# A change to a kernel

A Trainium2 kernel in raw Bass. Each change is traced through the code before it is run; then its result is given, and at the end why.

## The inputs

The reference program's inputs, by name, type and shape:

~~~text
x: float32 [32, 64, 256]
ctx_2048: float32 [32, 64, 256]
mask_BxS2_bf1: bool [32, 64]
L0_xattn_ln1_w: float32 [256]
L0_xattn_ln1_b: float32 [256]
L0_xattn_q_w: float32 [256, 256]
L0_xattn_q_b: float32 [256]
L0_xattn_k_w: float32 [256, 256]
L0_xattn_k_b: float32 [256]
L0_xattn_v_w: float32 [256, 256]
L0_xattn_v_b: float32 [256]
L0_xattn_cproj_w: float32 [256, 256]
L0_xattn_cproj_b: float32 [256]
L0_xattn_ln2_w: float32 [256]
L0_xattn_ln2_b: float32 [256]
L0_xattn_fc_w: float32 [256, 1024]
L0_xattn_fc_b: float32 [1024]
L0_xattn_proj_w: float32 [1024, 256]
L0_xattn_proj_b: float32 [256]
~~~

## The kernel

This version passes the check below. Parts that the changes do not touch are left out, as marked.

~~~python
from contextlib import ExitStack
import numpy as np
import concourse.bass as bass
from concourse import mybir
F32 = mybir.dt.float32
F32R = mybir.dt.float32r
BF16 = mybir.dt.bfloat16
U8 = mybir.dt.uint8
ALU = mybir.AluOpType
ACT = mybir.ActivationFunctionType
AX = mybir.AxisListType
P = 128
B, S, D, H = 32, 64, 256, 16
HD = D // H
INNER = 4 * D
N = B * S
KC = D // P
MB = INNER // P
GT = 256
TT = GT // P
G = N // GT
# ... lines 22 to 24 left out
SCALE = 1.0 / float(np.sqrt(np.float32(HD)))
MASKED = -(2.0 ** 100)
PARTS = 3
Q_SLOTS = (0, 0, 0, 1, 1, 2)
K_SLOTS = (0, 1, 2, 0, 1, 0)
MASK_ROW = HD * len(Q_SLOTS)
# ... lines 31 to 37 stand in the diff
    return (h % 8) * 2 + h // 8
class Group:
    def __init__(self, j, c):
        self.j, self.c = j, c
        self.slot = c % 2
    def count(self, per_group, k=0):
        const = per_group * self.c + k
        if isinstance(self.j, int):
            return 2 * per_group * self.j + const
        return self.j * (2 * per_group) + const
    def loads(self, per_load, before=0):
        const = per_load * (self.c // 2 + 1 - before)
        if isinstance(self.j, int):
            return per_load * self.j + const
        return self.j * per_load + const
    def start(self):
        return self.count(GT)
def wait(eng, sem, value):
    if isinstance(value, int) and value <= 0:
        return
    eng.wait_ge(sem, value)
def build(nc, x, ctx_t, mask, cols, cproj_b, proj_b, q_w, k_w, v_w, cproj_w, fc_w, proj_w, out):
# ... lines 60 to 62 left out
    out_rows = out.rearrange("(t p) d -> p t d", p=P)
    with ExitStack() as stack:
# ... lines 65 to 71 left out
        w_raw = {n: sb(f"w_raw_{n}", [P, KC, D]) for n in names}
        w_hi = {n: sb(f"w_hi_{n}", [P, KC, D], F32R) for n in names}
        w_lo = {n: sb(f"w_lo_{n}", [P, KC, D], F32R) for n in names}
        fc_raw = sb("fc_raw", [P, KC, INNER])
        fc_hi = sb("fc_hi", [P, KC, INNER], F32R)
        fc_lo = sb("fc_lo", [P, KC, INNER], F32R)
        proj_raw = sb("proj_raw", [P, MB, D])
        proj_hi = sb("proj_hi", [P, MB, D], F32R)
        proj_lo = sb("proj_lo", [P, MB, D], F32R)
        col = sb("col", [P, N_COLS])
        q_bias = sb("q_bias", [P, KC])
        fc_bias = sb("fc_bias", [P, MB])
# ... lines 84 to 97 left out
        ctx_in = [sb(f"ctx_in{s}", [P, KC, GT]) for s in range(2)]
        ctx_hi = sb("ctx_hi", [P, KC, GT], F32R)
        ctx_lo = sb("ctx_lo", [P, KC, GT], F32R)
# ... lines 101 to 109 left out
        q_stack = [sb(f"q_stack{s}", [P, H, GT], BF16) for s in range(2)]
        k_stack = [sb(f"k_stack{s}", [P, H, GT], BF16) for s in range(2)]
# ... lines 112 to 123 left out
        hb = [sb(f"hb{s}", [P, TT, D]) for s in range(2)]
# ... lines 125 to 132 left out
        g_hi = sb("g_hi", [P, MB, GT], F32R)
        g_lo = sb("g_lo", [P, MB, GT], F32R)
# ... lines 135 to 139 left out
        bank5 = psum("bank5", [P, 2, 256])
        bank6 = psum("bank6", [P, 2, 256])
        bank7 = psum("bank7", [P, 2, KC, P])
        n_t_ps = bank4[0:PARTS * H, 0, 0:P]
        fc_bank = [bank4, bank5, bank4, bank5]
        w_loaded = {n: sem(f"w_loaded_{n}") for n in ("q", "k", "v", "c", "fc", "proj")}
# ... lines 146 to 150 left out
        q_stacked = [sem(f"q_stacked{s}") for s in range(2)]
        k_stacked = [sem(f"k_stacked{s}") for s in range(2)]
        stored = [sem(f"stored{s}") for s in range(2)]
        idents_zeroed = sem("idents_zeroed")
        idents_ready = sem("idents_ready")
# ... lines 156 to 158 left out
        stacks_set = [sem(f"stacks_set{s}") for s in range(2)]
        v_zeroed = sem("v_zeroed")
        mask_ready = sem("mask_ready")
        vb_repeated = sem("vb_repeated")
        w_high = sem("w_high")
        w_split = sem("w_split")
        bias_summed = sem("bias_summed")
        bias_ready = sem("bias_ready")
# ... lines 167 to 174 left out
        projected = sem("projected")
        z2_turned = sem("z2_turned")
        fc_made = sem("fc_made")
        mlp_made = sem("mlp_made")
# ... lines 179 to 182 left out
        v_even_kept = sem("v_even_kept")
# ... lines 184 to 188 left out
        gelued = sem("gelued")
# ... lines 190 to 205 left out
        v_odd_kept = sem("v_odd_kept")
# ... lines 207 to 211 left out
        g_split = sem("g_split")
        y_made = sem("y_made")
        ctx_high = sem("ctx_high")
        ctx_split = sem("ctx_split")
        rs1_made = sem("rs1_made")
        rs2_made = sem("rs2_made")
        xb_made = sem("xb_made")
        hb_made = sem("hb_made")
        k_third = sem("k_third")
# ... lines 221 to 231 stand in the diff
            for i in range(1, first):
                step(Group(0, i + 1), Group(0, i), Group(0, i - 1))
            if LOOPED:
                with eng.Fori(0, (last - first + 1) // 2) as j:
                    for c in range(2):
                        step(Group(j, c + first + 1), Group(j, c + first), Group(j, c + first - 1))
            else:
                for i in range(first, last + 1):
                    step(Group(0, i + 1), Group(0, i), Group(0, i - 1))
            for i in range(last + 1, G + 1):
                step(Group(0, i + 1) if i + 1 < G else None, Group(0, i) if i < G else None, Group(0, i - 1))
        @block.sync
        def _(sp):
            def stack_up(g, name, slots, stacks, stacked, made):
                for k in range(PARTS):
                    sp.wait_ge(made[k], g.count(1, 1))
                    for n in range(len(slots)):
                        if slots[n] == k:
                            sp.dma_start(stacks[g.slot][HD * n:HD * (n + 1), :, :]
                                         .rearrange("r (h m) t -> r h (m t)", m=KC),
                                         part[name, k][:].rearrange("p m t -> p (m t)")) \
                              .then_inc(stacked[g.slot], 16)
            def stack_mask(g):
                sp.dma_start(k_stack[g.slot][MASK_ROW:MASK_ROW + 1, :, :],
                             mask_row[0:1, bass.ds(g.start(), GT)].unsqueeze(1).broadcast_to([1, H, GT])) \
                  .then_inc(k_stacked[g.slot], 16)
            def stack_k(g):
                stack_up(g, "k", K_SLOTS, k_stack, k_stacked, (k_lead, k_second, k_third))
            def stack_q(g):
# ... lines 261 to 267 stand in the diff
            def step(a, b, c, ahead=True):
                if a is not None:
                    if c is None:
                        sp.wait_ge(stacks_set[1], 2)
                    wait(sp, shifted, a.count(4, -4))
                    stack_mask(a)
                    stack_k(a)
                    stack_q(a)
# ... lines 276 to 284 stand in the diff
                sp.dma_start(x_in[g.slot][:], x_rows[:, bass.ds(g.count(TT), TT), :]).then_inc(x_loaded[g.slot], 16)
            def load_ctx(g):
                wait(sp, ctx_split, g.count(1, -1))
                sp.dma_start(ctx_in[g.slot][:],
                             ctx_v[:, :, bass.ds(g.start(), GT)]).then_inc(ctx_loaded[g.slot], 16)
            def load_w(name, dst, w):
                sp.dma_start(dst[:], w.rearrange("(k p) n -> p k n", p=P)).then_inc(w_loaded[name], 16)
            load_ctx(Group(0, 0))
            load_w("k", w_raw["k"], k_w)
            load_x(Group(0, 0))
            load_w("v", w_raw["v"], v_w)
            sp.dma_start(col[:], cols[:, :]).then_inc(col_loaded, 16)
            load_w("q", w_raw["q"], q_w)
            sp.dma_start(mask_u8[:], mask.rearrange("(a n) -> a n", a=1)).then_inc(mask_loaded, 16)
            load_w("c", w_raw["c"], cproj_w)
            sp.dma_start(cb_rows[:], cproj_b.rearrange("(a n) -> a n", a=1).broadcast_to([P, D])).then_inc(rows_loaded, 16)
            load_w("fc", fc_raw, fc_w)
            sp.dma_start(pb_rows[:], proj_b.rearrange("(a n) -> a n", a=1).broadcast_to([P, D])).then_inc(rows_loaded, 16)
            load_ctx(Group(0, 1))
            load_x(Group(0, 1))
            load_w("proj", proj_raw, proj_w)
            first_step(Group(0, 0))
            step(Group(0, 1), Group(0, 0), None)
            if LOOPED:
                with sp.Fori(0, (G - 4) // 2) as j:
                    for c in range(2):
                        step(Group(j, c + 2), Group(j, c + 1), Group(j, c))
            else:
# ... lines 313 to 321 stand in the diff
            gp.memset(ident[:], 0.0).then_inc(idents_zeroed, 1)
            gp.memset(ident_b[:], 0.0).then_inc(idents_zeroed, 1)
            gp.memset(power[:], -0.5)
            pool.wait_ge(idents_zeroed, 2)
            for t in (ident, ident_b):
                gp.affine_select(out=t[:], in_=t[:], compare_op=ALU.not_equal, fill=1.0, base=0,
                                 pattern=[[-1, P]], channel_multiplier=1).then_inc(idents_ready, 1)
# ... lines 329 to 335 left out
            def rest_of_ctx(a):
                pool.wait_ge(ctx_loaded[a.slot], a.loads(16))
                wait(pool, v_made, a.count(1))
                pool.wait_ge(ctx_high, a.count(1, 1))
                gp.tensor_tensor(ctx_lo[:], ctx_in[a.slot][:], ctx_hi[:].bitcast(F32),
                                 ALU.subtract).then_inc(ctx_split, 1)
# ... lines 342 to 345 left out
            def x_and_bias(a):
                pool.wait_ge(x_loaded[a.slot], a.loads(16))
                wait(pool, hid_made, a.count(2, -2))
# ... lines 349 to 355 stand in the diff
                    gp.memset(v_bd[s][:], 0.0).then_inc(v_zeroed, 1)
                third(a, "k", k_second, k_stacked, 16 * LOADS_K, k_third)
                pool.wait_ge(bias_ready, 2)
                x_and_bias(a)
                third(a, "q", q_second, q_stacked, 16 * LOADS_Q, q_third)
                set_select()
            def step(a, b, c):
# ... lines 363 to 369 stand in the diff
                    third(a, "k", k_second, k_stacked, 16 * LOADS_K, k_third)
                    x_and_bias(a)
                if b is not None:
                    rest_of_o(b, 0)
                if a is not None:
                    third(a, "q", q_second, q_stacked, 16 * LOADS_Q, q_third)
                if b is not None:
# ... lines 377 to 382 stand in the diff
                if not (isinstance(g.j, int) and g.c == 0):
                    wait(pool, stacked[before.slot], before.loads(per_load))
                gp.tensor_tensor(part[n, 2][:], rest[n][:], part[n, 1][:], ALU.subtract).then_inc(made, 1)
            def row_scale(g, p):
                pool.wait_ge(var2_made, g.count(2, p + 1))
                gp.tensor_tensor(rs2[:, p:p + 1], ve2[:, p:p + 1], power[:, 0:1], ALU.pow).then_inc(rs2_made, 1)
            def keep_hidden(g, p):
                pool.wait_ge(hid_made, g.count(2, p + 1))
                if p == 0:
                    wait(pool, y_made, g.count(1, -1))
                gp.tensor_tensor(hb[g.slot][:, p, :], hid[:, p, :], pb_rows[:], ALU.add).then_inc(hb_made, 1)
            def rest_of_o(g, p):
                pool.wait_ge(o_high, g.count(2, p + 1))
                wait(pool, projected, g.count(2, p))
                gp.tensor_tensor(o_lo[:], o[:], o_hi[:].bitcast(F32), ALU.subtract).then_inc(o_split, 1)
            run_steps(pool, first_step, step)
        @block.scalar
        def _(act):
# ... lines 401 to 403 left out
            def lead(g, n, made, bank, bias, stacked, per_load, first):
                act.wait_ge(made, g.count(1, 1))
                before = Group(g.j, g.c - 1)
                if not (isinstance(g.j, int) and g.c == 0):
                    wait(act, stacked[before.slot], before.loads(per_load))
# ... lines 409 to 429 left out
            def chunk(g, m):
# ... lines 431 to 434 left out
                last.then_inc(gelued, 1)
            def high(dst, src, count):
                sc.copy(dst[:], src[:]).then_inc(count, 1)
            def high_of_ctx(a):
                act.wait_ge(ctx_loaded[a.slot], a.loads(16))
                wait(act, v_made, a.count(1))
                high(ctx_hi, ctx_in[a.slot], ctx_high)
            def keep_even_v(a, zeroed=False):
                act.wait_ge(v_made, a.count(1, 1))
                if zeroed:
                    act.wait_ge(v_zeroed, 2)
                wait(act, weighed, a.count(2, -2))
                for par in range(2):
                    last = sc.copy(
                        v_bd[a.slot][S * par:S * par + S, :, :, par, :]
                        .rearrange("p (t b) h d -> p t b h d", b=2)[:, :, 0, :, :],
                        bank6[0:S, :, :].rearrange("p t (h w d) -> p t h w d", w=2, d=HD)[:, :, :, par, :])
                last.then_inc(v_even_kept, 1)
            def high_of_z(a):
                act.wait_ge(z_turned, a.count(1, 1))
                wait(act, q_made, a.count(1))
                high(z_hi, bank1, z_high)
            def lead_k(a):
                lead(a, "k", k_made, bank0, col[:, COLS["k_b"]:COLS["k_b"] + KC], k_stacked, 16 * LOADS_K, k_lead)
            def lead_q(a):
                lead(a, "q", q_made, bank1, q_bias, q_stacked, 16 * LOADS_Q, q_lead)
            def first_step(a):
# ... lines 462 to 482 stand in the diff
                for k in range(KC):
                    w2 = col[:, COLS["ln2_w"] + k:COLS["ln2_w"] + k + 1]
                    sc.activation(fc_hi[:, k, :], fc_raw[:, k, :], ACT.Copy, scale=w2).then_inc(w_high, 1)
                act.wait_ge(idents_ready, 2)
            def step(a, b, c):
# ... lines 488 to 492 left out
                    lead_k(a)
                if b is not None:
                    keep_maxima(b, 0)
# ... lines 496 to 505 stand in the diff
                    act.wait_ge(z2_turned, c.count(1, 1))
                    wait(act, fc_made, c.count(4))
                    high(z2_hi, bank0, z2_high)
                if b is not None:
                    exp(b, 1)
# ... lines 511 to 516 stand in the diff
                    o_lead(b, 0)
                if c is not None:
                    if c.c == 0 and isinstance(c.j, int):
                        act.wait_ge(bias_ready, 3)
# ... lines 521 to 527 left out
                if b is not None and c is None:
                    act.wait_ge(w_loaded["proj"], 16)
# ... lines 530 to 532 left out
        def _(dve):
            ve = nc.vector
            def rest_of_w(name, count):
                dve.wait_ge(w_high, count)
                ve.tensor_tensor(w_lo[name][:], w_raw[name][:], w_hi[name][:].bitcast(F32),
                                 ALU.subtract).then_inc(w_split, 1)
            def carry_wait():
                ve.memset(wait_carrier[:], 0.0)
            def maxima(g, p):
                dve.wait_ge(scored, g.count(2, p + 1))
                ve.reduce_max(mx[:], scores[:, :, :].rearrange("p s (h k) -> p (s h) k", k=S),
                              AX.X).then_inc(maxed, 1)
                dve.wait_ge(maxed, g.count(2, p + 1))
                wait(dve, n_turned, g.count(2, p))
                ve.tensor_scalar(n_parts[:, 0, :], mx[:], -1.0, None, ALU.mult).then_inc(n_lead, 1)
                dve.wait_ge(n_lead, g.count(2, p + 1))
                ve.scalar_tensor_tensor(n_rest[:], mx[:], -1.0, n_parts[:, 0, :],
                                        ALU.mult, ALU.subtract).then_inc(n_left, 1)
                dve.wait_ge(n_left, g.count(2, p + 1))
                ve.tensor_copy(n_parts[:, 1, :], n_rest[:]).then_inc(n_second, 1)
                dve.wait_ge(n_second, g.count(2, p + 1))
                ve.tensor_tensor(n_parts[:, 2, :], n_rest[:], n_parts[:, 1, :], ALU.subtract).then_inc(n_split, 1)
            def hidden(g, p):
                bank = (bank1, bank5)[p]
                dve.wait_ge(projected, g.count(2, p + 1))
                dve.wait_ge(xb_made, g.count(1, 1))
                wait(dve, hb_made, g.count(2, p - 1))
                ve.tensor_tensor(hid[:, p, :], bank[:, 0, :], xb[g.slot][:, p, :], ALU.add).then_inc(hid_made, 1)
                dve.wait_ge(hid_made, g.count(2, p + 1))
                ve.bn_stats(st2[:, p, :], hid[:, p, :]).then_inc(st2_made, 1)
                dve.wait_ge(st2_made, g.count(2, p + 1))
                carry_wait()
                ve.bn_aggr(mv2[:, p, :], st2[:, p, :]).then_inc(mv2_made, 1)
                dve.wait_ge(mv2_made, g.count(2, p + 1))
                ve.tensor_scalar(ve2[:, p:p + 1], mv2[:, p, 1:2], EPS, None, ALU.add).then_inc(var2_made, 1)
            def normal2(g, p):
                dve.wait_ge(rs2_made, g.count(2, p + 1))
                wait(dve, z2_turned, g.count(1))
                ve.tensor_scalar(z2[:, p, :], hid[:, p, :], mv2[:, p, 0:1], rs2[:, p:p + 1],
                                 ALU.subtract, ALU.mult).then_inc(z2_made, 1)
            def left(g, n, lead, bank, bias, second, rest_made):
                dve.wait_ge(lead, g.count(1, 1))
                wait(dve, second, g.count(1))
                for m in range(KC):
                    last = ve.scalar_tensor_tensor(rest[n][:, m, :], bank[:, m, :], bias[:, m:m + 1],
                                                   part[n, 0][:, m, :], ALU.add, ALU.subtract)
                last.then_inc(rest_made, 1)
            def outputs(g, p):
                dve.wait_ge(weighed, g.count(2, p + 1))
                ve.reciprocal(recip[:], bank7[:, 1, :, :]).then_inc(recip_made, 1)
                dve.wait_ge(recip_made, g.count(2, p + 1))
                wait(dve, o_split, g.count(2, p))
                ve.tensor_tensor(o[:], bank7[:, 0, :, :], recip[:], ALU.mult).then_inc(o_made, 1)
            def parts_of(g, m):
                dve.wait_ge(gelued, g.count(4, m + 1))
                wait(dve, mlp_made, g.count(1))
                ve.tensor_copy(g_hi[:, 2 * m:2 * m + 2, :], gelu[:, 2 * m:2 * m + 2, :]).then_inc(g_high, 1)
# ... lines 590 to 600 stand in the diff
                    last = ve.bn_aggr(mv1[:, t, :], st1[:, t, :])
                last.then_inc(mv1_made, 1)
                dve.wait_ge(mv1_made, a.count(1, 1))
                ve.tensor_scalar(ve1[:], mv1[:, :, 1], EPS, None, ALU.add).then_inc(var1_made, 1)
            def normal1(a):
                dve.wait_ge(rs1_made, a.count(1, 1))
                wait(dve, z_turned, a.count(1))
                for t in range(TT):
                    last = ve.tensor_scalar(z[:, t, :], x_in[a.slot][:, t, :], mv1[:, t, 0:1], rs1[:, t:t + 1],
                                            ALU.subtract, ALU.mult)
                last.then_inc(z_made, 1)
            def left_k(a):
                left(a, "k", k_lead, bank0, col[:, COLS["k_b"]:COLS["k_b"] + KC], k_third, k_left)
            def left_q(a):
                left(a, "q", q_lead, bank1, q_bias, q_third, q_left)
            def keep_odd_v(a):
                dve.wait_ge(v_made, a.count(1, 1))
                wait(dve, weighed, a.count(2, -2))
                for par in range(2):
                    last = ve.tensor_copy(
                        v_bd[a.slot][S * par:S * par + S, :, :, par, :]
                        .rearrange("p (t b) h d -> p t b h d", b=2)[:, :, 1, :, :],
                        bank6[S:P, :, :].rearrange("p t (h w d) -> p t h w d", w=2, d=HD)[:, :, :, par, :])
                last.then_inc(v_odd_kept, 1)
            def rest_of_z(a):
                dve.wait_ge(z_high, a.count(1, 1))
                wait(dve, q_made, a.count(1))
# ... lines 628 to 635 stand in the diff
                ve.memset(ones_bd[:], 0.0).then_inc(ones_zeroed, 1)
                dve.wait_ge(ones_zeroed, 1)
# ... lines 638 to 700 stand in the diff
                    parts_of(c, 1)
                if b is not None:
                    outputs(b, 1)
                if c is not None:
                    parts_of(c, 2)
                    parts_of(c, 3)
# ... lines 707 to 721 stand in the diff
            mm = nc.tensor.matmul
            def three_pass(out_ap, a_hi, a_lo, b_hi, b_lo, first, last):
                mm(out_ap, a_hi, b_hi, start=first, stop=False, skip_group_check=True)
                mm(out_ap, a_lo, b_hi, start=False, stop=False, skip_group_check=True)
                return mm(out_ap, a_hi, b_lo, start=False, stop=last, skip_group_check=True)
            def by_feature(bank, name, r_hi, r_lo):
                for m in range(KC):
                    cols_m = slice(P * m, P * m + P)
                    for k in range(KC):
                        last = three_pass(bank[:, m, :], w_hi[name][:, k, cols_m], w_lo[name][:, k, cols_m],
# ... lines 732 to 738 left out
            def score(g, p):
                wait(pe, exped, g.count(4, 2 * p))
                q, k = q_stack[g.slot], k_stack[g.slot]
                for h in range(H):
                    for b in range(2):
                        rows = slice(S * (2 * p + b), S * (2 * p + b) + S)
                        last = mm(scores[S * b:S * b + S, h // 8, S * (h % 8):S * (h % 8) + S],
                                  q[:, head_pos(h), rows], k[:, head_pos(h), rows], start=True, stop=True,
                                  skip_group_check=True)
                last.then_inc(scored, 1)
# ... lines 749 to 752 left out
            def shift(g, p):
                q, k = q_stack[g.slot], k_stack[g.slot]
                pe.wait_ge(n_kept, g.count(2, p + 1))
                for s in range(2):
# ... lines 757 to 759 left out
                    for i in range(4):
                        for b in range(2):
                            rows = slice(S * (2 * p + b), S * (2 * p + b) + S)
# ... lines 763 to 782 left out
            def project(g, p, g_next):
                pe.wait_ge(o_split, g.count(2, p + 1))
                if p == 0:
                    if g_next is not None:
                        pe.wait_ge(q_left, g_next.count(1, 1))
                    bank = bank1
                else:
                    bank = bank5
                for k in range(KC):
                    last = three_pass(bank[:, 0, :], o_hi[:, k, :], o_lo[:, k, :], w_hi["c"][:, k, :],
                                      w_lo["c"][:, k, :], k == 0, k == KC - 1)
                last.then_inc(projected, 1)
# ... lines 795 to 802 left out
            def make_k(a):
                pe.wait_ge(ctx_split, a.count(1, 1))
                wait(pe, z2_split, a.count(1, -2))
                by_feature(bank0, "k", ctx_hi, ctx_lo).then_inc(k_made, 1)
            def make_v(a, t):
                if t == 0:
                    wait(pe, y_made, a.count(1, -2))
                rows = slice(P * t, P * t + P)
                for k in range(KC):
                    last = three_pass(bank6[:, t, :], ctx_hi[:, k, rows], ctx_lo[:, k, rows],
                                      w_hi["v"][:, k, :], w_lo["v"][:, k, :], t == 0 and k == 0, k == KC - 1)
                if t == TT - 1:
                    last.then_inc(v_made, 1)
            def turn_z(a):
                pe.wait_ge(z_made, a.count(1, 1))
                wait(pe, hid_made, a.count(2, -3))
                turn(bank1, z).then_inc(z_turned, 1)
            def make_q(a):
                pe.wait_ge(z_split, a.count(1, 1))
                by_feature(bank1, "q", z_hi, z_lo).then_inc(q_made, 1)
            def column_sums(out_cols, w_name_raw, vec, blocks):
                for m in range(blocks):
                    for k in range(KC):
                        last = mm(out_cols[:, m:m + 1], w_name_raw[:, k, P * m:P * m + P],
                                  col[:, COLS[vec] + k:COLS[vec] + k + 1],
                                  start=(m == 0 and k == 0), stop=(k == KC - 1), skip_group_check=True)
                last.then_inc(bias_summed, 1)
# ... lines 830 to 842 stand in the diff
                for k in range(KC):
# ... lines 844 to 871 stand in the diff
                    shift(b, 0)
                if a is not None:
                    turn_z(a)
                if b is not None:
                    score(b, 1)
                    if c is None:
                        pe.wait_ge(v_even_kept, 1)
# ... lines 879 to 884 stand in the diff
                    if a is not None:
                        pe.wait_ge(k_left, a.count(1, 1))
                    turn(bank0, z2).then_inc(z2_turned, 1)
                if b is not None:
                    shift(b, 1)
                if a is not None:
# ... lines 891 to 898 stand in the diff
                if b is not None:
                    weigh(b, 1)
                if c is not None:
                    for m in (2, 3):
                        pe.wait_ge(gelued, c.count(4, m - 1))
                        fc_chunk(c, m)
                if b is not None:
# ... lines 906 to 925 stand in the diff
    import concourse.bacc as bacc
    from concourse.bass_utils import run_bass_kernel_spmd
    def by_partition(name):
        return np.asarray(inputs["L0_xattn_" + name]).reshape(-1, P).T
    def head_minor(w):
        halves = w.reshape(*w.shape[:-1], KC, P // HD, HD)
        return np.swapaxes(halves, -1, -2).reshape(w.shape)
    inputs = dict(inputs)
    for n in ("q_w", "q_b", "k_w", "k_b"):
        inputs["L0_xattn_" + n] = head_minor(np.asarray(inputs["L0_xattn_" + n]))
    arrays = {
        "x": np.asarray(inputs["x"]).reshape(N, D),
# ... lines 938 to 951 left out
~~~

## The check

Each version is built for the chip and then run in the instruction-level simulator with its race detector on. The run must end, and the outputs must be finite and agree with the reference within bounds. A version can fail by a data race, a semaphore race, a deadlock, NaN or inf, wrong values, a read of memory that it has not written, or a refusal by the build. The simulator fills memory that was never written with NaN and refuses most reads of bytes that still belong to an earlier tile. The race detector takes semaphore waits and drains, with what follows from them, as order. Queue order serves between TensorE's matmuls and transposes, except in the row-tile case below; on another engine it does not order a compute instruction's write after an earlier compute instruction's read, whatever the distance. It also counts as data races, when nothing orders them, two engines on one PSUM bank and 32-partition quadrant, reads included; two matmuls from different row tiles of one tiling mode into one bank and quadrant; and two Pool instructions in which different Q7 cores both read or both write the same 16 partitions, the cores being counted from each operand's start partition. A wait on an engine's compute instruction covers its earlier compute instructions. Most reads of SBUF or PSUM bytes last written under another tensor's name are refused, padding included.

## Change 1, to the kernel above

~~~diff
--- before.py
+++ after.py
@@ -31,7 +31,8 @@
 LOADS_Q = len(Q_SLOTS)
 LOADS_K = len(K_SLOTS) + 1
 FC_CHUNKS = MB // 2
-LOOPED = True
+LOOPED = False
+PAIR_OF_ONES = float(np.array([0x3F803F80], np.uint32).view(np.float32)[0])
 COLS = {"ln1_w": 0, "ln1_b": 2, "q_b": 4, "k_b": 6, "v_b": 8, "ln2_w": 10, "ln2_b": 12, "fc_b": 14}
 N_COLS = 14 + MB
 def head_pos(h):
@@ -221,11 +222,13 @@
         q_third = sem("q_third")
         o_split = sem("o_split")
         block = stack.enter_context(nc.Block())
-        def set_stacks(eng, s):
-            pair_of_ones = float(np.array([0x3F803F80], np.uint32).view(np.float32)[0])
-            for stacks, word in ((k_stack, 0.0), (q_stack, pair_of_ones)):
-                eng.memset(stacks[s][MASK_ROW:P, :, :].rearrange("p h t -> p (h t)").bitcast(F32), word) \
-                   .then_inc(stacks_set[s], 1)
+        def set_stack(eng, s, stacks, word):
+            eng.memset(stacks[s][MASK_ROW:P, :, :].rearrange("p h t -> p (h t)").bitcast(F32), word) \
+               .then_inc(stacks_set[s], 1)
+        def first_full(c):
+            return c.c == 0 and isinstance(c.j, int)
+        def mlp_out(t, last):
+            return bank7[:, 0, :, :].rearrange("p k t -> p (k t)") if t and last else bank6[:, t, :]
         def run_steps(eng, first_step, step, first=3, last=G - 2):
             first_step(Group(0, 0))
             step(Group(0, 1), Group(0, 0), None)
@@ -261,7 +264,7 @@
                 stack_up(g, "q", Q_SLOTS, q_stack, q_stacked, (q_lead, q_second, q_third))
             def first_step(a):
                 stack_k(a)
-                sp.wait_ge(stacks_set[0], 2)
+                sp.wait_ge(stacks_set[0], 1)
                 sp.wait_ge(mask_ready, 1)
                 stack_mask(a)
                 stack_q(a)
@@ -276,9 +279,13 @@
                     if ahead:
                         load_x(Group(a.j, a.c + 1))
                         load_ctx(Group(a.j, a.c + 1))
-                if c is not None:
+                if c is not None and b is not None:
                     sp.wait_ge(y_made, c.count(1, 1))
                     sp.dma_start(out_rows[:, bass.ds(c.count(TT), TT), :], y[c.slot][:]).then_inc(stored[c.slot], 16)
+                if b is None:
+                    for t in range(TT):
+                        sp.wait_ge(y_made, c.count(1, 1 + t))
+                        sp.dma_start(out_rows[:, c.count(TT, t), :], y[c.slot][:, t, :]).then_inc(stored[c.slot], 16)
             def load_x(g):
                 wait(sp, z_made, g.count(1, -1))
                 wait(sp, xb_made, g.count(1, -1))
@@ -313,9 +320,10 @@
                 for i in range(1, G - 3):
                     step(Group(0, i + 1), Group(0, i), Group(0, i - 1))
             for i in range(G - 3, G + 1):
-                step(Group(0, i + 1) if i + 1 < G else None, None, Group(0, i - 1), ahead=i + 2 < G)
-            for s in range(2):
-                sp.wait_ge(stored[s], 16 * (G // 2))
+                step(Group(0, i + 1) if i + 1 < G else None, Group(0, i) if i < G else None, Group(0, i - 1),
+                     ahead=i + 2 < G)
+            sp.wait_ge(stored[0], 16 * (G // 2))
+            sp.wait_ge(stored[1], 16 * (G // 2 - 1 + TT))
         @block.gpsimd
         def _(pool):
             gp = nc.gpsimd
@@ -349,7 +357,6 @@
                 gp.tensor_tensor(xb[a.slot][:], x_in[a.slot][:],
                                  c_bias[:].unsqueeze(1).broadcast_to([P, TT, D]), ALU.add).then_inc(xb_made, 1)
             def first_step(a):
-                rest_of_ctx(a)
                 pool.wait_ge(idents_ready, 2)
                 scale_1(a)
                 for s in range(2):
@@ -363,7 +370,7 @@
                 if a is not None:
                     rest_of_ctx(a)
                     scale_1(a)
-                if c is not None:
+                if c is not None and b is not None:
                     row_scale(c, 1)
                     keep_hidden(c, 1)
                 if a is not None:
@@ -377,6 +384,9 @@
                     rest_of_o(b, 1)
                     row_scale(b, 0)
                     keep_hidden(b, 0)
+                if b is not None and a is None:
+                    row_scale(b, 1)
+                    keep_hidden(b, 1)
             def third(g, n, second, stacked, per_load, made):
                 pool.wait_ge(second, g.count(1, 1))
                 before = Group(g.j, g.c - 1)
@@ -462,21 +472,21 @@
                 act.wait_ge(w_loaded["k"], 16)
                 high(w_hi["k"], w_raw["k"], w_high)
                 high_of_ctx(a)
-                act.wait_ge(w_loaded["v"], 16)
-                high(w_hi["v"], w_raw["v"], w_high)
                 act.wait_ge(w_loaded["q"], 16)
                 act.wait_ge(col_loaded, 16)
                 for k in range(KC):
                     w1 = col[:, COLS["ln1_w"] + k:COLS["ln1_w"] + k + 1]
                     last = sc.activation(w_hi["q"][:, k, :], w_raw["q"][:, k, :], ACT.Copy, scale=w1)
                 last.then_inc(w_high, 1)
+                act.wait_ge(w_loaded["v"], 16)
+                high(w_hi["v"], w_raw["v"], w_high)
                 lead_k(a)
                 high_of_z(a)
                 second(a, "k", k_left, k_second)
-                keep_even_v(a, zeroed=True)
                 act.wait_ge(bias_ready, 1)
                 lead_q(a)
                 second(a, "q", q_left, q_second)
+                keep_even_v(a, zeroed=True)
                 act.wait_ge(w_loaded["c"], 16)
                 high(w_hi["c"], w_raw["c"], w_high)
                 act.wait_ge(w_loaded["fc"], 16)
@@ -496,10 +506,8 @@
                 if b is not None:
                     exp(b, 0)
                 if a is not None:
+                    high_of_z(a)
                     second(a, "k", k_left, k_second)
-                if a is not None:
-                    keep_even_v(a, zeroed=c is None)
-                    high_of_z(a)
                 if b is not None:
                     keep_maxima(b, 1)
                 if c is not None:
@@ -511,6 +519,7 @@
                 if c is not None:
                     fetch_table(ACT.Gelu_apprx_tanh)
                 if a is not None:
+                    keep_even_v(a, zeroed=c is None)
                     lead_q(a)
                     second(a, "q", q_left, q_second)
                 if b is not None:
@@ -590,11 +599,12 @@
                 dve.wait_ge(g_high, g.count(4, m + 1))
                 ve.tensor_tensor(g_lo[:, 2 * m:2 * m + 2, :], gelu[:, 2 * m:2 * m + 2, :],
                                  g_hi[:, 2 * m:2 * m + 2, :].bitcast(F32), ALU.subtract).then_inc(g_split, 1)
-            def normal1_stats(a):
+            def stats1(a):
                 dve.wait_ge(x_loaded[a.slot], a.loads(16))
                 for t in range(TT):
                     last = ve.bn_stats(st1[:, t, :], x_in[a.slot][:, t, :])
                 last.then_inc(st1_made, 1)
+            def variance1(a):
                 dve.wait_ge(st1_made, a.count(1, 1))
                 carry_wait()
                 for t in range(TT):
@@ -628,8 +638,10 @@
                 ve.tensor_tensor(z_lo[:], bank1[:], z_hi[:].bitcast(F32), ALU.subtract).then_inc(z_split, 1)
             def first_step(a):
                 rest_of_w("k", 1)
-                normal1_stats(a)
-                rest_of_w("v", 2)
+                dve.wait_ge(ctx_high, 1)
+                ve.tensor_tensor(ctx_lo[:], ctx_in[0][:], ctx_hi[:].bitcast(F32), ALU.subtract).then_inc(ctx_split, 1)
+                stats1(a)
+                variance1(a)
                 dve.wait_ge(col_loaded, 16)
                 ve.tensor_copy(vb_rep[:], col[:, COLS["v_b"]:COLS["v_b"] + KC].unsqueeze(2)
                                .broadcast_to([P, KC, P])).then_inc(vb_repeated, 1)
@@ -638,63 +650,57 @@
                 for w in range(2):
                     ve.memset(ones_bd[S * w:S * w + S, w, :], 1.0).then_inc(ones_ready, 1)
                 normal1(a)
-                dve.wait_ge(w_high, 3)
+                dve.wait_ge(w_high, 2)
                 for k in range(KC):
                     w1 = col[:, COLS["ln1_w"] + k:COLS["ln1_w"] + k + 1]
                     last = ve.scalar_tensor_tensor(w_lo["q"][:, k, :], w_raw["q"][:, k, :], w1,
                                                    w_hi["q"][:, k, :].bitcast(F32), ALU.mult, ALU.subtract)
                 last.then_inc(w_split, 1)
-                left_k(a)
-                rest_of_z(a)
+                rest_of_w("v", 3)
                 dve.wait_ge(mask_loaded, 16)
                 ve.tensor_scalar(mask_row[:], mask_u8[:], 1.0, -MASKED, ALU.subtract,
                                  ALU.mult).then_inc(mask_ready, 1)
-                dve.wait_ge(v_zeroed, 2)
-                keep_odd_v(a)
+                left_k(a)
+                rest_of_z(a)
+                set_stack(ve, 0, k_stack, 0.0)
                 dve.wait_ge(bias_summed, 1)
                 ve.tensor_tensor(q_bias[:], bank7[:, 0, 0, 0:KC], col[:, COLS["q_b"]:COLS["q_b"] + KC],
                                  ALU.add).then_inc(bias_ready, 1)
+                left_q(a)
+                set_stack(ve, 0, q_stack, PAIR_OF_ONES)
                 dve.wait_ge(bias_summed, 2)
                 dve.wait_ge(rows_loaded, 32)
                 ve.tensor_tensor(c_bias[:], bank5[:, 0, :], cb_rows[:], ALU.add).then_inc(bias_ready, 1)
-                left_q(a)
-                set_stacks(ve, 0)
+                dve.wait_ge(v_zeroed, 2)
+                keep_odd_v(a)
+                set_stack(ve, 1, k_stack, 0.0)
+                set_stack(ve, 1, q_stack, PAIR_OF_ONES)
                 rest_of_w("c", 4)
-                for k in range(KC):
-                    w2 = col[:, COLS["ln2_w"] + k:COLS["ln2_w"] + k + 1]
-                    dve.wait_ge(w_high, 5 + k)
-                    ve.scalar_tensor_tensor(fc_lo[:, k, :], fc_raw[:, k, :], w2, fc_hi[:, k, :].bitcast(F32),
-                                            ALU.mult, ALU.subtract).then_inc(w_split, 1)
-                dve.wait_ge(bias_summed, 3)
-                ve.tensor_tensor(fc_bias[:], bank5[:, 1, 0:MB], col[:, COLS["fc_b"]:COLS["fc_b"] + MB],
-                                 ALU.add).then_inc(bias_ready, 1)
             def step(a, b, c):
-                if b is not None and c is None:
-                    normal1_stats(a)
-                    set_stacks(ve, 1)
-                if b is not None:
+                if a is not None:
+                    stats1(a)
+                if c is None or first_full(c):
                     maxima(b, 0)
-                if a is not None and c is not None:
-                    normal1_stats(a)
-                if c is not None:
+                if a is not None:
+                    variance1(a)
+                if c is not None and b is not None:
                     hidden(c, 1)
                 if a is not None:
                     normal1(a)
-                if c is not None:
+                if c is not None and b is not None:
                     normal2(c, 1)
                 if a is not None:
                     left_k(a)
-                    keep_odd_v(a)
+                    rest_of_z(a)
                 if b is not None:
                     maxima(b, 1)
                     outputs(b, 0)
-                if a is not None:
-                    rest_of_z(a)
                 if c is not None:
                     dve.wait_ge(z2_high, c.count(1, 1))
                     wait(dve, fc_made, c.count(4))
                     ve.tensor_tensor(z2_lo[:], bank0[:], z2_hi[:].bitcast(F32), ALU.subtract).then_inc(z2_split, 1)
                 if a is not None:
+                    keep_odd_v(a)
                     left_q(a)
                 if c is not None:
                     parts_of(c, 0)
@@ -707,15 +713,35 @@
                 if b is not None:
                     hidden(b, 0)
                     normal2(b, 0)
-                if c is not None:
+                if b is not None and a is None:
+                    hidden(b, 1)
+                    normal2(b, 1)
+                if a is not None and c is not None:
+                    maxima(a, 0)
+                if c is not None and b is not None:
                     dve.wait_ge(mlp_made, c.count(1, 1))
                     dve.wait_ge(hb_made, c.count(2, 2))
                     wait(dve, stored[c.slot], c.loads(16, before=1))
                     ve.tensor_tensor(y[c.slot][:], bank6[:], hb[c.slot][:], ALU.add).then_inc(y_made, 1)
-                if b is not None and c is None:
+                if b is None:
+                    dve.wait_ge(stored[c.slot], c.loads(16, before=1))
+                    for t in range(TT):
+                        dve.wait_ge(mlp_made, c.count(1, 1 + t))
+                        dve.wait_ge(hb_made, c.count(2, 1 + t))
+                        ve.tensor_tensor(y[c.slot][:, t, :], mlp_out(t, last=True), hb[c.slot][:, t, :],
+                                         ALU.add).then_inc(y_made, 1)
+                if c is None:
+                    for k in range(KC):
+                        w2 = col[:, COLS["ln2_w"] + k:COLS["ln2_w"] + k + 1]
+                        dve.wait_ge(w_high, 5 + k)
+                        ve.scalar_tensor_tensor(fc_lo[:, k, :], fc_raw[:, k, :], w2, fc_hi[:, k, :].bitcast(F32),
+                                                ALU.mult, ALU.subtract).then_inc(w_split, 1)
                     dve.wait_ge(w_high, 7)
                     ve.tensor_tensor(proj_lo[:], proj_raw[:], proj_hi[:].bitcast(F32),
                                      ALU.subtract).then_inc(w_split, 1)
+                    dve.wait_ge(bias_summed, 3)
+                    ve.tensor_tensor(fc_bias[:], bank5[:, 1, 0:MB], col[:, COLS["fc_b"]:COLS["fc_b"] + MB],
+                                     ALU.add).then_inc(bias_ready, 1)
             run_steps(dve, first_step, step)
         @block.tensor
         def _(pe):
@@ -830,13 +856,15 @@
             def first_step(a):
                 pe.wait_ge(w_split, 1)
                 make_k(a)
+                pe.wait_ge(idents_ready, 2)
+                turn_z(a)
                 pe.wait_ge(col_loaded, 16)
                 pe.wait_ge(w_loaded["q"], 16)
                 column_sums(bank7[:, 0, 0, 0:KC], w_raw["q"], "ln1_b", KC)
                 pe.wait_ge(w_split, 2)
+                make_q(a)
+                pe.wait_ge(w_split, 3)
                 make_v(a, 0)
-                pe.wait_ge(idents_ready, 2)
-                turn_z(a)
                 make_v(a, 1)
                 pe.wait_ge(w_loaded["c"], 16)
                 pe.wait_ge(vb_repeated, 1)
@@ -844,28 +872,37 @@
                     last = mm(bank5[:, 0, :], vb_rep[:, k, :], w_raw["c"][:, k, :], start=(k == 0),
                               stop=(k == KC - 1), skip_group_check=True)
                 last.then_inc(bias_summed, 1)
-                pe.wait_ge(w_split, 3)
-                make_q(a)
-                pe.wait_ge(w_loaded["fc"], 16)
-                pe.wait_ge(bias_ready, 2)
-                column_sums(bank5[:, 1, 0:MB], fc_raw, "ln2_b", MB)
+            def first_score(g):
+                pe.wait_ge(k_stacked[g.slot], g.loads(16 * LOADS_K))
+                pe.wait_ge(q_stacked[g.slot], g.loads(16 * LOADS_Q))
+                score(g, 0)
+            def mlp(g, m, t, last_group=False):
+                rows = slice(P * t, P * t + P)
+                for k in (2 * m, 2 * m + 1):
+                    last = three_pass(mlp_out(t, last_group), g_hi[:, k, rows], g_lo[:, k, rows],
+                                      proj_hi[:, k, :], proj_lo[:, k, :],
+                                      k == 0 and (t == 0 or last_group), k == MB - 1)
+                return last
             def step(a, b, c):
-                if c is None:
+                early = c is None or first_full(c)
+                if early:
+                    pe.wait_ge(v_even_kept, a.count(1))
+                    pe.wait_ge(v_odd_kept, a.count(1))
+                if c is not None and b is not None:
+                    project(c, 1, a)
+                if a is not None:
                     make_k(a)
-                if b is not None:
-                    pe.wait_ge(k_stacked[b.slot], b.loads(16 * LOADS_K))
-                    pe.wait_ge(q_stacked[b.slot], b.loads(16 * LOADS_Q))
-                    score(b, 0)
-                if c is not None:
-                    project(c, 1, a)
-                if a is not None:
-                    if c is not None:
-                        make_k(a)
-                    make_v(a, 0)
+                if early:
+                    if c is None:
+                        pe.wait_ge(stacks_set[0], 2)
+                    first_score(b)
+                if a is not None:
+                    if early:
+                        make_v(a, 0)
                 if b is not None:
                     turn_maxima(b, 0)
                 if a is not None:
-                    make_v(a, 1)
+                    make_v(a, 1 if early else 0)
                 if b is not None:
                     if c is None:
                         pe.wait_ge(select_set, 1 + PARTS)
@@ -879,6 +916,9 @@
                         pe.wait_ge(v_odd_kept, 1)
                         pe.wait_ge(ones_ready, 2)
                     weigh(b, 0)
+                if a is not None and not early:
+                    make_v(a, 1)
+                if b is not None:
                     turn_maxima(b, 1)
                 if c is not None:
                     pe.wait_ge(z2_made, c.count(2, 2))
@@ -891,8 +931,9 @@
                     make_q(a)
                 if c is not None:
                     pe.wait_ge(z2_split, c.count(1, 1))
-                    if c.c == 0 and isinstance(c.j, int):
+                    if first_full(c):
                         pe.wait_ge(w_split, 7)
+                        pe.wait_ge(bias_ready, 3)
                     fc_chunk(c, 0)
                     pe.wait_ge(hid_made, c.count(2, 2))
                     fc_chunk(c, 1)
@@ -906,20 +947,34 @@
                     if c is None:
                         pe.wait_ge(w_split, 4)
                     project(b, 0, a)
-                if c is not None:
+                if c is None:
+                    pe.wait_ge(w_loaded["fc"], 16)
+                    pe.wait_ge(bias_ready, 2)
+                    column_sums(bank5[:, 1, 0:MB], fc_raw, "ln2_b", MB)
+                elif b is not None:
                     if a is not None:
                         pe.wait_ge(v_even_kept, a.count(1, 1))
                         pe.wait_ge(v_odd_kept, a.count(1, 1))
                     else:
                         pe.wait_ge(y_made, c.count(1))
                     for m in range(FC_CHUNKS):
+                        if m == FC_CHUNKS - 1:
+                            if a is not None:
+                                first_score(a)
+                            else:
+                                pe.wait_ge(gelued, c.count(4, 4))
+                                project(b, 1, a)
                         pe.wait_ge(g_split, c.count(4, m + 1))
                         for t in range(TT):
-                            rows = slice(P * t, P * t + P)
-                            for k in (2 * m, 2 * m + 1):
-                                last = three_pass(bank6[:, t, :], g_hi[:, k, rows], g_lo[:, k, rows],
-                                                  proj_hi[:, k, :], proj_lo[:, k, :], k == 0 and t == 0, k == MB - 1)
+                            last = mlp(c, m, t)
                     last.then_inc(mlp_made, 1)
+                else:
+                    pe.wait_ge(y_made, c.count(1))
+                    for t in range(TT):
+                        for m in range(FC_CHUNKS):
+                            pe.wait_ge(g_split, c.count(4, m + 1))
+                            last = mlp(c, m, t, last_group=True)
+                        last.then_inc(mlp_made, 1)
             run_steps(pe, first_step, step)
 _INS = ("x", "ctx_t", "mask", "cols", "cproj_b", "proj_b", "q_w", "k_w", "v_w", "cproj_w", "fc_w", "proj_w")
 def kernel(**inputs):
~~~

### Trace

1. Hunks in order.
- `LOOPED = False`, `PAIR_OF_ONES` constant.
- `set_stacks` becomes `set_stack`, one stack per call; `first_full`, `mlp_out` (bank6, or bank7 for the last group's t=1).
- SP `first_step`: `stacks_set[0]` threshold 2 to 1.
- SP output: last group stored as TT separate DMAs on `stored[1]`.
- SP tail: step arguments, final `stored` totals.
- Pool: `rest_of_ctx` leaves `first_step`; `row_scale`/`keep_hidden` p=1 moved for the last b.
- ACT: q weights before v weights; `keep_even_v` later; `high_of_z` earlier.
- DVE: `stats1`/`variance1` split, group 0's `ctx_lo`, moved setup, `maxima(a, 0)` a step early, fc_lo, proj_lo and `fc_bias` at the end of the c-None step.
- PE: `turn_z`, `make_q` earlier; fc `column_sums` (bank5) to the end of the c-None step; `first_score` early; `mlp` helper.

2. Trip counts. N = 2048, GT = 256, G = 8. `run_steps` does i=0 (c None), i=1,2, i=3..6, i=7 (a None, b=G7, c=G6), i=8 (c=G7 alone). SP does 0, 1..4, 5..8. All j are the integer 0, so `first_full(c)` holds only for c=G0, at i=1.

3. Does `maxima` run once per group and half? i=0 gives G0 p0, p1; i=1 gives G1 p0, G1 p1, then G2 p0; i=2 gives G2 p1, G3 p0; i=6 ends with G7 p0; i=7 does G7 p1. PE scores in the same sequence: `first_score` at i=0, at i=1, then `first_score(a)` at m=3. The counts 2g+p+1 match.

4. Could `first_score(a)` at i=1 deadlock? It needs G2's stacks. SP issues them at the head of its step after `shifted >= 4`, before its `y_made` wait. Pool's `third(a,"q")` precedes its row_scale(b,0). `exped >= 8` comes from ACT's `exp(b,1)`, ahead of the chunks. DVE reaches `maxima(a,0)` after `parts_of(c,3)`, and PE's score precedes only the last quarter of mlp. No cycle appears.

5. Is a PSUM reader overtaken by the early score? The next `turn_maxima` into bank4 follows `maxima(a,0)`, which stands on DVE after `parts_of(c,3)`, which waited for `gelued` 4. The gelu reads of bank4 are therefore covered.

6. The stacks: k of slot 0 is set first, bumping `stacks_set[0]` to 1, so the SP threshold 1 covers the k memset, which the mask-row DMA (partition 96) overwrites. stack_q touches partitions 0..95 only, clear of the memset at 96..127. PE waits `stacks_set[0] >= 2` before score 0. The DVE increments both, so no threshold is met ambiguously.

7. Does `ctx_split` now have two incrementers unsafely? DVE makes value 1; Pool's G1 `rest_of_ctx` waits `v_made` 1, which follows PE's `ctx_split` wait. Ordered.

8. Last group. `y_made` before it is 7; t=0 makes 8, t=1 makes 9; SP waits `c.count(1, 1+t)` = 8, 9. `mlp_made` likewise 8, 9; `hb_made` 15, 16. Slot 1 stores: G1, G3, G5 give 48, then two give 80 = 16*(4-1+2). The DVE's `loads(16, before=1)` = 48. In bank7, `mlp_out(1, True)` follows `g_split`, issued on DVE long after `outputs(b,1)` of G7 read that bank. Each t starts its own bank with `start=True`. This closes.

9. Step i=7: `project(b, 1, a)` writes bank5 after `gelued >= c.count(4,4)`, so ACT's chunk reads of bank5 are finished. DVE `hidden(b,1)` waits projected 16, reached before mlp's m=3. No deadlock.

10. bank5 around the i=0 / i=1 boundary. PE's tail of i=0 (c None) is:
`pe.wait_ge(w_loaded["fc"], 16)`, `pe.wait_ge(bias_ready, 2)`, `column_sums(bank5[:, 1, 0:MB], fc_raw, "ln2_b", MB)`, bringing `bias_summed` to 3. The `bias_ready` 2 wait covers DVE's c_bias read of bank5. The question is who holds PE back until the new sums are read.

11. The reader is now DVE's very last i=0 instruction: `dve.wait_ge(bias_summed, 3)`, then `ve.tensor_tensor(fc_bias[:], bank5[:, 1, 0:MB], ...)`, raising `bias_ready` to 3. It stands behind hidden(G0,0), normal2(G0,0), both fc_lo passes and a `w_high` 7 wait for proj_lo.

12. PE's i=1 begins with a=G2, b=G1, c=G0. `early` is true: waits `v_even_kept >= 2` and `v_odd_kept >= 2`. These come from G1's keep_even_v and keep_odd_v at i=0, and the DVE one precedes its left_q, well before step 11's read. Then `project(c, 1, a)`: its only wait for p=1 is `pe.wait_ge(o_split, g.count(2, p + 1))` = 2, since the `q_left` wait is under p == 0. It writes `bank5[:, 0, :]` on all 128 partitions.

13. Does `o_split >= 2` imply the fc_bias read? Pool's `rest_of_o(G0,1)` waits `o_high` 2 and `projected` 1. `projected` 1 is PE's own project(G0,0), before column_sums. `o_high` follows `outputs(G0,1)`, which is on DVE before hidden(G0,0) and so before fc_bias. o_lead's body is left out, but it is unchanged, and the visible ACT wait on `bias_ready` 3 comes in the c branch of i=1. Nothing printed leads from fc_bias to this write.

14. The first PE wait on `bias_ready` 3 is in `if first_full(c)` just before `fc_chunk(c, 0)`, after project(c,1). It arrives too late for the write of `project(c, 1, a)` to bank5. In the earlier arrangement fc_bias was in DVE's first_step, ahead of every `outputs`, so `o_split` carried the order.

15. Are the bytes distinct? Yes: [P,2,256] fp32 is 2048 bytes, one bank, with halves 0 and 1. The Trainium skill's PSUM page says a TensorE write and a VectorE read on one bank and quadrant collide even at disjoint columns, and that `first_mm` clears bits but not data. So values would survive in memory, yet the unordered pair is a bank conflict.

16. Weighing. The rest of the schedule closes by counts. The project(G0,1) write against the fc_bias read of bank5 is unordered on every schedule, and DVE's long tail makes real overlap likely. The forecast is a data race, a PSUM bank conflict on bank5; the remaining uncertainty is an order in left-out ACT lines.

Verdict before the run: it fails with a data race (chance of passing: 8 in 100).

### Result

The version failed with a data race.

~~~text
PsumBankConflict: PSUM bank conflict (core 0): DVE READ(bank5) and the earlier PE WRITE(bank5) both use PSUM bank 5, partitions 0-31, and nothing orders them: the earlier instruction is PE instruction #324 and engine DVE is only synchronized with PE instructions through #318.
Prior Instruction I-2348 :  PE Matmult out=[dt.float32@bank5_set:[[512, 128], [1, 256]]] in=[dt.float32r@w_lo_c_set+256:[[512, 128], [1, 256]], dt.float32r@o_hi_set+128:[[256, 128], [1, 128]]] start_tensor_calc=False stop_tensor_calc=True tile_size=(128, 128) tile_position=(0, 0)  update:S[projected]++1
Current Instruction I-1171 : DVE TensorTensor wait:S[bias_summed]>=3 out=[dt.float32@fc_bias_set:[[8, 128], [1, 8]]] in=[dt.float32@bank5_set+256:[[512, 128], [1, 8]], dt.float32@col_set+14:[[22, 128], [1, 8]]] op=AluOpType.add  update:S[bias_ready]++1
~~~

## Trying a fix

Steps 12 to 14 found it. PE I-2348 is the last matmul of project(G0, 1), writing the first half of `bank5`; DVE I-1171, waiting `bias_summed` 3, reads its second half for `fc_bias`. PE needs `bias_ready` 3 before that call.

~~~diff
--- before.py
+++ after.py
@@ -890,4 +890,6 @@
                     pe.wait_ge(v_odd_kept, a.count(1))
                 if c is not None and b is not None:
+                    if first_full(c):
+                        pe.wait_ge(bias_ready, 3)
                     project(c, 1, a)
                 if a is not None:
~~~

`bias_ready` 3 is raised by the `fc_bias` read itself, so every matmul of project(G0, 1) follows it. The read needs `bias_summed` 3 from the end of PE's previous step and `w_high` up to 7, likely raised in ACT's same step, so no cycle appears. The early score, bank6 and bank7 reuse and the last group's counts close on paper. The remaining risk is another conflict that this one hid, in left-out lines. Chance of passing: 87 in 100.

The patched version passed the check.

The run confirms that the wait before `project(c, 1, a)` orders the pair and that no second fault shows; the patched version was not run on a chip. The patch cures the fault. It gives up the overlap of PE's next step, from `project(c, 1, a)` on, with the end of DVE's c-None step, the `fc_lo` and `proj_lo` passes included. The later `bias_ready` 3 wait is now redundant and could go. The forecast's "likely raised in ACT's same step" guesses at left-out lines.

## Why change 1 failed

The rule comes from the check: two engines on one PSUM bank and 32-partition quadrant need an order between them, reads included, and disjoint columns do not help. In the passing kernel the `fc_bias` add stood in DVE's `first_step`, ahead of every `outputs`, so `o_split` carried the order to PE.

On a chip. The Trainium skill's PSUM page says overlapping accesses of this kind raise PSUM_COLLISION and mostly return wrong data to the reader, so a chip is exposed whenever the two overlap.

The trace in hindsight. Steps 10 to 14 decided it, and they hold. The result settles step 13's doubt, which rested on the left-out body of `o_lead`: nothing there orders the pair. Steps 4, 5 and 9 also lean on left-out ACT bodies (`exp`, `chunk`). The patched version's pass agrees with their finding of no deadlock or conflict in the simulator. The counts hold when redone: `o_split` 2, `stored[1]` 48 + 32 = 80, `y_made` 8 and 9.

To carry over. When a PSUM read moves later on its engine, find the next write to that bank and 32-partition quadrant by another engine, even in other columns, and check that waits order the two. If the write would overwrite what is read, it must come after the read; in other columns either order serves. An existing wait on the same semaphore further down the writer's queue does not protect it.
